# A change to a kernel

A Trainium2 kernel in raw Bass. Each change is traced through the code before it is run; then its result is given, and at the end why.

## The inputs

From the reference program:

~~~python
kernel_name = 'mk_conv_seq_d4_conv_nhwc128_7061f4'
~~~

The reference program's inputs, by name, type and shape:

~~~text
x: float32 [4, 64, 64, 128]
L0_conv_ln1_w: float32 [128]
L0_conv_ln1_b: float32 [128]
L0_conv_in_proj_w: float32 [128, 512]
L0_conv_conv_w: float32 [256, 1, 3, 3]
L0_conv_conv_b: float32 [256]
L0_conv_x_proj_w: float32 [4, 40, 256]
L0_conv_dt_w: float32 [4, 256, 8]
L0_conv_dt_b: float32 [4, 256]
L0_conv_A_log: float32 [1024, 16]
L0_conv_Ds: float32 [1024]
L0_conv_onorm_w: float32 [256]
L0_conv_onorm_b: float32 [256]
L0_conv_out_proj_w: float32 [256, 128]
L0_conv_ln2_w: float32 [128]
L0_conv_ln2_b: float32 [128]
L0_conv_fc1_w: float32 [128, 512]
L0_conv_fc1_b: float32 [512]
L0_conv_fc2_w: float32 [512, 128]
L0_conv_fc2_b: float32 [128]
L1_conv_norm1_w: float32 [128]
L1_conv_norm1_b: float32 [128]
L1_conv_in_proj_w: float32 [512, 128]
L1_conv_conv_w: float32 [256, 1, 3, 3]
L1_conv_conv_b: float32 [256]
L1_conv_x_proj_w: float32 [4, 40, 256]
L1_conv_dt_projs_w: float32 [4, 256, 8]
L1_conv_dt_projs_b: float32 [4, 256]
L1_conv_A_logs: float32 [1024, 16]
L1_conv_Ds: float32 [1024]
L1_conv_out_norm_w: float32 [256]
L1_conv_out_norm_b: float32 [256]
L1_conv_out_proj_w: float32 [128, 256]
L1_conv_norm2_w: float32 [128]
L1_conv_norm2_b: float32 [128]
L1_conv_fc1_w: float32 [512, 128]
L1_conv_fc1_b: float32 [512]
L1_conv_fc2_w: float32 [128, 512]
L1_conv_fc2_b: float32 [128]
L2_conv_ln1_scale: float32 [128]
L2_conv_ln1_bias: float32 [128]
L2_conv_w1: float32 [128, 256]
L2_conv_b1: float32 [256]
L2_conv_wdw: float32 [256]
L2_conv_bdw: float32 [256]
L2_conv_wse: float32 [128, 128]
L2_conv_bse: float32 [128]
L2_conv_w2: float32 [128, 128]
L2_conv_b2: float32 [128]
L2_conv_ln2_scale: float32 [128]
L2_conv_ln2_bias: float32 [128]
L2_conv_wf1: float32 [128, 256]
L2_conv_bf1: float32 [256]
L2_conv_wf2: float32 [128, 128]
L2_conv_bf2: float32 [128]
L2_conv_beta: float32 [1, 1, 1, 128]
L2_conv_gamma: float32 [1, 1, 1, 128]
L3_conv_norm1_w: float32 [128]
L3_conv_norm1_b: float32 [128]
L3_conv_in_proj_w: float32 [512, 128]
L3_conv_conv_w: float32 [256, 1, 3, 3]
L3_conv_conv_b: float32 [256]
L3_conv_x_proj_w: float32 [4, 40, 256]
L3_conv_dt_projs_w: float32 [4, 256, 8]
L3_conv_dt_projs_b: float32 [4, 256]
L3_conv_A_logs: float32 [1024, 16]
L3_conv_Ds: float32 [1024]
L3_conv_out_norm_w: float32 [256]
L3_conv_out_norm_b: float32 [256]
L3_conv_out_proj_w: float32 [128, 256]
L3_conv_norm2_w: float32 [128]
L3_conv_norm2_b: float32 [128]
L3_conv_fc1_w: float32 [512, 128]
L3_conv_fc1_b: float32 [512]
L3_conv_fc2_w: float32 [128, 512]
L3_conv_fc2_b: float32 [128]
~~~

## The kernel

This version passes the check below. Parts that the changes do not touch are left out, as marked.

~~~python
from contextlib import ExitStack
import numpy as np
import concourse.bass as bass
from concourse import mybir
F32 = mybir.dt.float32
BF16 = mybir.dt.bfloat16
ALU = mybir.AluOpType
ACT = mybir.ActivationFunctionType
AX_X = mybir.AxisListType.X
P = 128
NB, HW, C = 4, 64, 128
L = HW * HW
DH = 2
N, R, K = 16, 8, 4
CH = 512
NCH = L // CH
ROWS = CH // HW
PW = HW + 2
FF = 4
DIRS = (0, 2, 1, 3)
STEPS = N * NCH * K
CHUNKS = NCH * K
RING = 4
LAG = 3
PE_SLOTS = {0: "project", 3: "step0", 5: "step1"}
ACT_SLOTS = {1: ("raw",), 2: ("hi",), 4: ("abs0", "relu0"), 5: ("exp0",), 6: ("abs1", "relu1"), 7: ("exp1",),
             8: ("log0",), 9: ("log1",), 10: ("mid",)}
DVE_SLOTS = {4: "rest", 8: "round", 12: "low", 13: "delta", 14: "input"}
POOL_SLOTS = {8: "error", 10: "log1p"}
MERGE = 2
LN_EXP = "natural_log_exp_and_others"
DT0 = 32
V_COLS = {}
# ... lines 34 to 40 left out
VW = _at
G_COLS = {}
# ... lines 43 to 48 left out
GW = _at
K_ID, K_128, K_256, K_EPS5, K_EPS6, K_ROW = 0, P, 2 * P, 3 * P, 3 * P + 1, 3 * P + 2
KW = 3 * P + 3
def program(nc, x_in, consts, sel_in, w0, w1, wg, w3, out):
    ctx = ExitStack()
    with ctx:
        def sb(name, shape, dt=F32):
            return ctx.enter_context(nc.sbuf_tensor(name, shape, dt))
        def sem(name):
            return ctx.enter_context(nc.semaphore(name))
        layers = [("scan", w0, ACT.Gelu), ("scan", w1, ACT.Gelu_apprx_tanh), ("gated", wg, None),
                  ("scan", w3, ACT.Gelu_apprx_tanh)]
        hidden = [nc.dram_tensor(f"hidden{i}", [NB, P, L], F32).ap() for i in range(3)]
        gates = nc.dram_tensor("gates", [P, DH, L], F32).ap()
        sources = [x_in, *hidden]
        targets = [*hidden, out]
        X0 = sb("X0", [P, DH, L])
        X1 = sb("X1", [P, DH, L])
        YP = sb("YP", [P, DH * PW * PW])
        W = sb("W", [P, VW])
        KC = sb("KC", [P, KW])
        SEL = sb("SEL", [P, 2 * N, P], BF16)
        ANEG = sb("ANEG", [P, K * DH * N])
        DTOT = sb("DTOT", [P, DH])
        SMALL = sb("SMALL", [P, 16])
        WK = sb("WK", [P, 12 * 2 * CH])
        HC = sb("HC", [P, RING, DH, CH])
        CS = sb("CS", [P, RING, CH])
        DIAG = CS[:, :, :].rearrange("p s (t c) -> p (s t) c", c=P)
        PARTS = sb("PARTS", [P, 2, CH], BF16)
        RAW = sb("RAW", [P, CH])
        CARRY = sb("CARRY", [P, N, DH])
        ZERO = sb("ZERO", [P, DH])
        PS = ctx.enter_context(nc.psum_tensor("PS", [P, 8, CH], F32))
        def work(i):
            return WK[:, 2 * CH * i:2 * CH * (i + 1)].rearrange("p (h l) -> p h l", h=DH)
        DELTA = [work(0), work(1)]
        DX = [work(2), work(3)]
        EXPV, LOGV = work(4), work(5)
        DBX = [work(6), work(7)]
        HS = [work(8 + i) for i in range(RING)]
        ROUND = DX
        PAD = YP[:, :].rearrange("p (h r c) -> p h r c", h=DH, r=PW)
        Y = YP[:, 0:DH * L].rearrange("p (h l) -> p h l", h=DH)
        YT = YP[:, 0:DH * L].rearrange("p (h r c) -> p h c r", h=DH, r=HW)
        SQ8 = WK[:, 0:NCH * 2 * CH].rearrange("p (t h l) -> p t h l", t=NCH, h=DH)
        SQ4 = WK[:, 0:L].rearrange("p (t l) -> p t l", t=NCH)
        RSTD = WK[:, 2 * L:3 * L].rearrange("p (t l) -> p t l", t=NCH)
        GL = WK[:, 0:2 * FF * CH].rearrange("p (s f l) -> p s f l", s=2, f=FF)
        OT = WK[:, 4 * CH * FF:4 * CH * FF + 2 * CH].rearrange("p (s l) -> p s l", s=2)
        SZT = [work(0), work(1)]
        XI, XN = X1[:, 0, :], X1[:, 1, :]
        YB, DAB, BB, CB, PB = PS[:, 0:2], PS[:, 2:4], PS[:, 4:6], PS[:, 6], PS[:, 7]
        ident, ones128, ones256 = KC[:, K_ID:K_ID + P], KC[:, K_128:K_128 + P], KC[:, K_256:K_256 + P]
        def col(i):
            return KC[:, i:i + 1]
        def wv(name, a=0, n=None):
            lo, hi = V_COLS[name]
            return W[:, lo + a:hi if n is None else lo + a + n]
        def wg_(name, a=0, n=None):
            lo, hi = G_COLS[name]
            return W[:, lo + a:hi if n is None else lo + a + n]
        def tok(t):
            return slice(t * CH, (t + 1) * CH)
        def both(ap):
            return ap.rearrange("p (o l) -> p o l", o=1).to_broadcast([P, DH, CH])
# ... lines 115 to 129 left out
        class Image:
            def __init__(self, layer, b):
                self.layer, self.b = layer, b
                self.scan_layer = {0: 0, 1: 1, 3: 2}.get(layer, 0)
            def all(self, per):
                return self.b * per + self.layer * NB * per
            def scan(self, per):
                return self.b * per + self.scan_layer * NB * per
            def own(self, per):
                return self.b * per
        class Chunk:
            def __init__(self, img, ki, j):
                self.k = DIRS[ki]
                self.o, self.back = self.k % 2, self.k // 2
                self.pos = j * -1 + (NCH - 1) if self.back else j
                self.i = img.scan(CHUNKS) + ki * NCH + j
                self.step = img.scan(STEPS) + (ki * NCH + j) * N
                self.X = X1 if self.o else X0
                self.turned = img.scan(DH) + DH
            def tokens(self):
                if isinstance(self.pos, int):
                    return slice(self.pos * CH, (self.pos + 1) * CH)
                return bass.ds(self.pos * CH, CH)
            def last(self):
                return 0 if self.back else CH - 1
            def run(self, ap):
                return ap[:, ::-1] if self.back else ap
            def out(self):
                if not self.o:
                    return Y[:, :, self.tokens()], YB
                cols = (slice(self.pos * ROWS, (self.pos + 1) * ROWS) if isinstance(self.pos, int)
                        else bass.ds(self.pos * ROWS, ROWS))
                return YT[:, :, cols, :], YB.rearrange("p h (c r) -> p h c r", r=HW)
        def scans(engine, img, body):
            for ki in range(K):
                before = Chunk(img, ki - 1, NCH - 1) if ki else None
                after = Chunk(img, ki + 1, 0) if ki + 1 < K else None
                body(Chunk(img, ki, 0), before, Chunk(img, ki, 1), 0)
                with engine.Fori(0, NCH // 2 - 1) as j:
                    for u in (1, 2):
                        body(Chunk(img, ki, 2 * j + u), Chunk(img, ki, 2 * j + (u - 1)),
                             Chunk(img, ki, 2 * j + (u + 1)), u % 2)
                body(Chunk(img, ki, NCH - 1), Chunk(img, ki, NCH - 2), after, 1)
        block = ctx.enter_context(nc.Block())
        @block.sync
        def _(sp):
            sp.dma_start(KC[:, :], consts).then_inc(s["consts_loaded"], 16)
            sp.dma_start(SEL[:, :, :], sel_in).then_inc(s["consts_loaded"], 16)
            for layer, (kind, weights, _) in enumerate(layers):
                if layer:
                    for q in range(2):
                        sp.wait_ge(s[f"out_stored{q}"], 16 * layer * NB * NCH // 2)
                sp.dma_start(W[:, 0:VW if kind == "scan" else GW], weights).then_inc(s["weights_loaded"], 16)
                src, dst = sources[layer], targets[layer]
                with sp.Fori(0, NB) as b:
                    img = Image(layer, b)
                    sp.dma_start(XI, src[bass.ds(b, 1)].rearrange("o p l -> p (o l)")).then_inc(s["x_loaded"], 16)
                    if kind == "scan":
# ... lines 188 to 190 left out
                        for q in range(2):
                            sp.wait_ge(s[f"gate_stored{q}"], (img.scan(NCH // 2) + NCH // 2) * 16)
                        sp.wait_ge(s["y_merged"], img.scan(CHUNKS) + 2 * NCH)
                        sp.dma_start(X0[:, :, :], gates).then_inc(s["gates_loaded"], 16)
                        sp.wait_ge(s["y_merged"], img.scan(CHUNKS) + CHUNKS)
                        sp.dma_start(XI, src[bass.ds(b, 1)].rearrange("o p l -> p (o l)")).then_inc(s["residual_loaded"], 16)
                    for t in range(NCH):
# ... lines 198 to 203 left out
        def _(pe):
            def layernorm(img, which, ready, per, count):
                base = img.all(2 * NCH) + which * NCH
                for t in range(NCH):
                    pe.wait_ge(s[ready], per + count(t))
                    pe.matmul(PS[:, t], ones128, XI[:, tok(t)], start=True, stop=True).then_inc(s["ln_mean"], 1)
                for t in range(NCH):
                    pe.wait_ge(s["ln_sq"], base + (t + 1))
                    pe.matmul(PS[:, t], ones128, SQ4[:, t], start=True, stop=True).then_inc(s["ln_var"], 1)
            def project(nxt):
                for h in range(DH):
                    mm = pe.matmul(PB, wv("x_proj", (nxt.k * DH + h) * P, P), nxt.X[:, h, nxt.tokens()],
                                   start=(h == 0), stop=(h == 1))
                mm.then_inc(s["proj_ready"], 1)
            def prepare(nxt, op):
                if op == "project":
                    project(nxt)
                if op == "step0":
                    pe.wait_ge(s["raw_ready"], nxt.i + 1)
                    step_size(nxt, 0)
                if op == "step1":
                    pe.wait_ge(s["v_used"], nxt.i * DH + 1)
                    step_size(nxt, 1)
            def step_size(nxt, h):
                pe.matmul(PB, wv("dt_w", (nxt.k * DH + h) * P, P)[DT0:DT0 + R + 1], RAW[DT0:DT0 + R + 1],
                          start=True, stop=True).then_inc(s["v_ready"], 1)
            def spread(bank, row, parity):
                return pe.matmul(bank, SEL[:, row], PARTS[:, parity], start=True, stop=True)
            def sum_states(n, half_bank, slot):
                for h in range(DH):
                    mm = pe.matmul(half_bank[:, h], ident, HC[:, slot, h], start=(n == 0), stop=(n == N - 1))
                mm.then_inc(s["ysum_done"], 1)
            def chunk(c, prev, nxt, par):
                for n in range(N):
                    st = c.step + n
                    if n + 2 < N or nxt:
                        pe.wait_ge(s["input_ready"], st + 1)
                        if n + 2 == N:
                            pe.wait_ge(s["parts_ready"], c.i + 2)
                        m = (n + 2) % N
                        spread(BB[:, n % 2], m, par if n + 2 < N else 1 - par).then_inc(s["b_ready"], 1)
                    if n + 1 < N or nxt:
                        pe.wait_ge(s["c_copied"], st + 1)
                        m = (n + 1) % N
                        spread(CB, N + m, par if n + 1 < N else 1 - par).then_inc(s["c_ready"], 1)
                    if n >= LAG or prev:
                        pe.wait_ge(s["readout_ready"], st - (LAG - 1))
                        if n == LAG and prev:
                            pe.wait_ge(s["y_merged"], c.i)
                        sum_states((n - LAG) % N, YB, (n - LAG) % RING)
                    if nxt and n in PE_SLOTS:
                        if PE_SLOTS[n] == "project":
                            if nxt.o and not c.o:
                                pe.wait_ge(s["turned"], c.turned)
                            pe.wait_ge(s["v_used"], c.i * DH + DH)
                        prepare(nxt, PE_SLOTS[n])
            pe.wait_ge(s["consts_loaded"], 32)
            for layer, (kind, _, _) in enumerate(layers):
                pe.wait_ge(s["weights_loaded"], 16 * (layer + 1))
                with pe.Fori(0, NB) as b:
                    img = Image(layer, b)
                    layernorm(img, 0, "x_loaded", img.all(16) + 16, lambda t: 0)
                    ln0 = img.all(2 * NCH)
                    if kind == "scan":
                        a = img.scan(NCH)
                        for t in range(NCH):
# ... lines 270 to 275 left out
                            for e in range(4):
                                mm = pe.matmul(PS[:, 4 * (t % 2) + e], wv("in_proj", e * C, C), XN[:, tok(t)],
                                               start=True, stop=True)
                                if e == 1:
                                    mm.then_inc(s["xx_ready"], 1)
                            mm.then_inc(s["z_ready"], 1)
                        pe.wait_ge(s["padded"], a + NCH)
                        pe.wait_ge(s["gate_ready"], a + NCH)
                        pe.wait_ge(s["border_zero"], img.scan(1) + 1)
                        pe.wait_ge(s["diagonals"], img.scan(1) + 1)
                        for t in range(NCH):
                            for tap in range(9):
                                dy, dx = divmod(tap, 3)
                                mm = pe.matmul(PS[:, t], DIAG[:, tap],
                                               PAD[:, 0, ROWS * t + dy:ROWS * (t + 1) + dy, dx:dx + HW],
                                               start=(tap == 0), stop=(tap == 8))
                            mm.then_inc(s["conv0_ready"], 1)
                        first = Chunk(img, 0, 0)
                        pe.wait_ge(s["x_half0"], a + NCH)
                        pe.wait_ge(s["x_half1"], img.scan(2) + 2)
                        for op in PE_SLOTS.values():
                            prepare(first, op)
                        pe.wait_ge(s["parts_ready"], first.i + 1)
                        spread(BB[:, 0], 0, 0).then_inc(s["b_ready"], 1)
                        spread(BB[:, 1], 1, 0).then_inc(s["b_ready"], 1)
                        spread(CB, N, 0).then_inc(s["c_ready"], 1)
                        scans(pe, img, chunk)
                        end = img.scan(STEPS) + STEPS
                        for n in range(N - LAG, N):
                            pe.wait_ge(s["readout_ready"], end - (N - 1 - n))
                            sum_states(n, YB, n % RING)
                        pe.wait_ge(s["y_merged"], img.scan(CHUNKS) + CHUNKS)
                        for t in range(NCH):
                            for h in range(DH):
                                mm = pe.matmul(PS[:, t], ones256, Y[:, h, tok(t)], start=(h == 0), stop=(h == 1))
                            mm.then_inc(s["on_mean"], 1)
                        for t in range(NCH):
                            pe.wait_ge(s["on_sq"], a + (t + 1))
                            for h in range(DH):
                                mm = pe.matmul(PS[:, t], ones256, SQ8[:, t, h], start=(h == 0), stop=(h == 1))
                            mm.then_inc(s["on_var"], 1)
                        for t in range(NCH):
                            pe.wait_ge(s["gated"], a + (t + 1))
                            for h in range(DH):
                                mm = pe.matmul(PS[:, t], wv("out_proj", h * C, C), Y[:, h, tok(t)],
                                               start=(h == 0), stop=(h == 1))
                            mm.then_inc(s["oproj"], 1)
                        layernorm(img, 1, "res_done", a, lambda t: t + 1)
                        ln1 = img.all(2 * NCH) + NCH
                        pe.wait_ge(s["ln_log"], ln1 + NCH)
                        def fc2(t):
                            pe.wait_ge(s["gelu_done"], img.scan(2 * NCH) + (2 * t + 2))
                            if t >= 2:
                                pe.wait_ge(s["out_ready"], img.all(NCH) + (t - 1))
                            for f in range(FF):
                                mm = pe.matmul(PS[:, 6 + t % 2], wv("fc2", f * C, C), GL[:, t % 2, f],
                                               start=(f == 0), stop=(f == FF - 1))
                            mm.then_inc(s["fc2_done"], 1)
                        for t in range(NCH):
                            pe.wait_ge(s["ln_out"], ln1 + (t + 1))
# ... lines 336 to 346 left out
                    else:
# ... lines 348 to 366 left out
                        def wf2(t):
                            pe.wait_ge(s["g_c"], g + (t + 1))
                            if t >= 2:
                                pe.wait_ge(s["g_o"], g + (t - 1))
                            pe.matmul(PS[:, 6 + t % 2], wg_("wf2"), GL[:, t % 2, 1], start=True, stop=True).then_inc(s["g_wf2"], 1)
                        for t in range(NCH):
                            pe.wait_ge(s["ln_out"], ln1 + (t + 1))
                            if t >= 3:
                                pe.wait_ge(s["g_c"], g + (t - 2))
                            for e in range(2):
                                mm = pe.matmul(PS[:, 2 * (t % 3) + e], wg_("wf1", e * C, C), XN[:, tok(t)],
                                               start=True, stop=True)
                            mm.then_inc(s["g_wf1"], 1)
                            if t:
                                wf2(t - 1)
                        wf2(NCH - 1)
        @block.vector
        def _(dve):
            def layernorm(img, which, w, bias):
                base = img.all(2 * NCH) + which * NCH
                for t in range(NCH):
                    dve.wait_ge(s["ln_mean"], base + (t + 1))
                    dve.tensor_tensor(XN[:, tok(t)], XI[:, tok(t)], PS[:, t], ALU.subtract).then_inc(s["ln_cent"], 1)
                for t in range(NCH):
                    dve.wait_ge(s["ln_rstd"], base + (t + 1))
                    dve.tensor_tensor(XN[:, tok(t)], XN[:, tok(t)], RSTD[:, t], ALU.mult).then_inc(s["ln_norm"], 1)
                    dve.wait_ge(s["ln_norm"], base + (t + 1))
                    dve.tensor_scalar(XN[:, tok(t)], XN[:, tok(t)], w, bias, ALU.mult, ALU.add).then_inc(s["ln_out"], 1)
            def prepare(nxt, par, op):
                i = nxt.i
                if op == "rest":
                    dve.wait_ge(s["hi_ready"], i + 1)
                    dve.tensor_tensor(RAW[64:128], RAW[64:128], PARTS[64:128, par], ALU.subtract)\
                       .then_inc(s["rest_ready"], 1)
                if op == "low":
                    dve.wait_ge(s["mid_ready"], i + 1)
                    dve.tensor_tensor(PARTS[96:128, par], RAW[96:128], PARTS[96:128, par], ALU.subtract)\
                       .then_inc(s["parts_ready"], 1)
                if op == "round":
                    dve.wait_ge(s["e_ready"], i * DH + DH)
                    dve.tensor_scalar(ROUND[par], EXPV, 1.0, -1.0, ALU.add, ALU.add).then_inc(s["round_ready"], 1)
                if op == "delta":
                    dve.wait_ge(s["log1p_ready"], i + 1)
                    dve.tensor_tensor(DELTA[par], DELTA[par], LOGV, ALU.add).then_inc(s["delta_ready"], 1)
                if op == "input":
                    dve.wait_ge(s["delta_ready"], i + 1)
                    dve.tensor_tensor(DX[par], DELTA[par], nxt.X[:, :, nxt.tokens()], ALU.mult).then_inc(s["dx_ready"], 1)
            def scan_input(st, slot, par):
                dve.wait_ge(s["b_ready"], st + 1)
                dve.tensor_tensor(DBX[slot], DX[par], both(BB[:, slot]), ALU.mult).then_inc(s["input_ready"], 1)
            def merge(c, first):
                dve.wait_ge(s["ysum_done"], c.step + N)
                to, sums = c.out()
                if first:
                    for h in range(DH):
                        ins = dve.scalar_tensor_tensor(to[:, h], c.X[:, h, c.tokens()], DTOT[:, h:h + 1], sums[:, h],
                                                       ALU.mult, ALU.add)
                else:
                    for h in range(DH):
                        ins = dve.tensor_tensor(to[:, h], to[:, h], sums[:, h], ALU.add)
                ins.then_inc(s["y_merged"], 1)
            def chunk(c, prev, nxt, par):
                for n in range(N):
                    st = c.step + n
                    if n + 1 < N or nxt:
                        if n + 1 == N:
                            dve.wait_ge(s["dx_ready"], nxt.i + 1)
                        if prev or n >= 1:
                            dve.wait_ge(s["state_ready"], st * DH)
                        scan_input(st + 1, (n + 1) % 2, par if n + 1 < N else 1 - par)
                    dve.wait_ge(s["input_ready"], st + 1)
                    if prev or n >= 4:
                        dve.wait_ge(s["carry_ready"], st - 3)
                        dve.wait_ge(s["readout_ready"], st - 3)
                    for h in range(DH):
                        dve.wait_ge(s["decay_ready"], st * DH + (h + 1))
                        dve.tensor_tensor_scan(c.run(HS[n % RING][:, h]), c.run(DAB[:, h]), c.run(DBX[n % 2][:, h]),
                                               CARRY[:, n, h:h + 1], ALU.mult, ALU.add).then_inc(s["state_ready"], 1)
                    if n == MERGE and prev:
                        merge(prev, prev.k == DIRS[0])
                    if nxt and n in DVE_SLOTS:
                        prepare(nxt, 1 - par, DVE_SLOTS[n])
            dve.memset(ZERO[:, :], 0.0).then_inc(s["carry_cleared"], 1)
            dve.memset(CARRY[:, :, :], 0.0).then_inc(s["carry_cleared"], 1)
            dve.wait_ge(s["consts_loaded"], 32)
            for layer, (kind, _, _) in enumerate(layers):
                dve.wait_ge(s["weights_loaded"], 16 * (layer + 1))
                lay = Image(layer, 0)
                if kind == "scan":
                    dve.tensor_reduce(DTOT[:, :], wv("Ds").rearrange("p (k h) -> p h k", h=DH), AX_X, ALU.add)\
                       .then_inc(s["derived"], 1)
                    dve.wait_ge(s["a_exp"], lay.scan_layer + 1)
                    dve.tensor_scalar(ANEG[:, :], ANEG[:, :], -1.0, None, ALU.mult).then_inc(s["derived"], 0 + 1)
                else:
                    dve.tensor_tensor(SMALL[:, 0:2], wg_("b1"), wg_("wdw"), ALU.mult).then_inc(s["g_small"], 1)
                    dve.wait_ge(s["g_small"], 1)
                    dve.tensor_tensor(SMALL[:, 0:2], SMALL[:, 0:2], wg_("bdw"), ALU.add)
                    dve.tensor_tensor(SMALL[:, 2:3], wg_("beta"), wg_("b2"), ALU.mult)
                    dve.tensor_tensor(SMALL[:, 3:4], wg_("gamma"), wg_("bf2"), ALU.mult).then_inc(s["g_small"], 1)
                with dve.Fori(0, NB) as b:
                    img = Image(layer, b)
                    layernorm_w = wv if kind == "scan" else wg_
                    if kind == "scan":
# ... lines 470 to 472 left out
                        for tap in range(9):
                            ins = dve.tensor_scalar(DIAG[:, tap], ident, wv("conv_w", tap, 1), None, ALU.mult)
                        ins.then_inc(s["diagonals"], 1)
                    layernorm(img, 0, layernorm_w("ln1_w"), layernorm_w("ln1_b"))
                    if kind == "scan":
# ... lines 478 to 486 left out
                        for tap in range(9):
# ... lines 488 to 493 left out
                            else:
                                ins = dve.tensor_scalar(conv, window, w, None, ALU.mult)
                            ins.then_inc(s["taps_done"], 1)
                        first = Chunk(img, 0, 0)
                        dve.wait_ge(s["x_half0"], a + NCH)
                        dve.wait_ge(s["x_half1"], img.scan(2) + 2)
                        for h in range(DH):
                            dve.tensor_copy(X1[:, h].rearrange("p (c r) -> p c r", r=HW),
                                            X0[:, h].rearrange("p (r c) -> p c r", c=HW)).then_inc(s["turned"], 1)
                        for op in DVE_SLOTS.values():
                            prepare(first, 0, op)
                        dve.wait_ge(s["dx_ready"], first.i + 1)
                        scan_input(first.step, 0, 0)
                        scans(dve, img, chunk)
                        merge(Chunk(img, K - 1, NCH - 1), False)
                        dve.wait_ge(s["y_merged"], img.scan(CHUNKS) + CHUNKS)
                        for t in range(NCH):
                            dve.wait_ge(s["on_mean"], a + (t + 1))
# ... lines 512 to 518 left out
                        for t in range(NCH):
                            dve.wait_ge(s["oproj"], a + (t + 1))
                            dve.tensor_tensor(XI[:, tok(t)], XI[:, tok(t)], PS[:, t], ALU.add).then_inc(s["res_done"], 1)
                        layernorm(img, 1, wv("ln2_w"), wv("ln2_b"))
                        for t in range(NCH):
# ... lines 524 to 526 left out
                            dve.scalar_tensor_tensor(OT[:, t % 2], PS[:, 6 + t % 2], wv("fc2_b"), XI[:, tok(t)],
                                                     ALU.add, ALU.add).then_inc(s["out_ready"], 1)
                    else:
                        g = img.own(NCH)
# ... lines 531 to 534 left out
                        dve.wait_ge(s["g_mult"], g + NCH)
                        dve.tensor_reduce(SMALL[:, 8:9], X0[:, 0], AX_X, ALU.add).then_inc(s["g_gap"], 1)
                        dve.wait_ge(s["g_att"], img.own(1) + 1)
                        dve.tensor_scalar(DIAG[:, 0], wg_("w2"), SMALL[:, 9:10], None, ALU.mult).then_inc(s["g_w2s"], 1)
                        for t in range(NCH):
                            dve.wait_ge(s["g_scaled"], g + (t + 1))
                            dve.tensor_tensor(XI[:, tok(t)], XI[:, tok(t)], X0[:, 1, tok(t)], ALU.add).then_inc(s["g_res"], 1)
                        layernorm(img, 1, wg_("ln2_w"), wg_("ln2_b"))
                        def result(t):
                            dve.wait_ge(s["g_o"], g + (t + 1))
                            if t >= 2:
                                dve.wait_ge(s[f"out_stored{t % 2}"], (img.all(NCH // 2) + t // 2) * 16)
                            dve.tensor_tensor(OT[:, t % 2], GL[:, t % 2, 2], XI[:, tok(t)], ALU.add).then_inc(s["out_ready"], 1)
                        for t in range(NCH):
                            dve.wait_ge(s["g_c1"], g + (t + 1))
                            if t >= 2:
                                dve.wait_ge(s["g_wf2"], g + (t - 1))
                            dve.scalar_tensor_tensor(GL[:, t % 2, 1], PS[:, 2 * (t % 3) + 1], wg_("bf1", 1, 1), GL[:, t % 2, 0],
                                                     ALU.add, ALU.mult).then_inc(s["g_c"], 1)
                            if t:
                                result(t - 1)
                        result(NCH - 1)
        @block.scalar
        def _(act):
            def layernorm(img, which, eps):
                base = img.all(2 * NCH) + which * NCH
                act.preload_act_table_set(LN_EXP)
                for t in range(NCH):
                    act.wait_ge(s["ln_cent"], base + (t + 1))
                    act.activation(SQ4[:, t], XN[:, tok(t)], ACT.Square).then_inc(s["ln_sq"], 1)
                for t in range(NCH):
                    act.wait_ge(s["ln_var"], base + (t + 1))
                    act.activation(RSTD[:, t], PS[:, t], ACT.Ln, bias=col(eps)).then_inc(s["ln_log"], 1)
                    act.wait_ge(s["ln_log"], base + (t + 1))
                    act.activation(RSTD[:, t], RSTD[:, t], ACT.Exp, scale=-0.5).then_inc(s["ln_rstd"], 1)
            def prepare(i, par, op, first=False):
                if op == "raw":
                    act.wait_ge(s["proj_ready"], i + 1)
                    if not first:
                        act.wait_ge(s["parts_ready"], i)
                    act.activation(RAW[:, :], PB, ACT.Identity, bias=col(K_ROW)).then_inc(s["raw_ready"], 1)
                if op == "hi":
                    act.wait_ge(s["raw_ready"], i + 1)
                    act.activation(PARTS[:, par], RAW[:, :], ACT.Copy).then_inc(s["hi_ready"], 1)
                if op == "mid":
                    act.wait_ge(s["rest_ready"], i + 1)
                    act.activation(PARTS[64:128, par], RAW[64:128], ACT.Copy).then_inc(s["mid_ready"], 1)
                h = 1 if op.endswith("1") else 0
                if op in ("abs0", "abs1"):
                    act.wait_ge(s["v_ready"], i * DH + (h + 1))
                    if h == 0 and not first:
                        act.wait_ge(s["log1p_ready"], i)
                    act.activation(EXPV[:, h], PB, ACT.Abs).then_inc(s["abs_done"], 1)
                if op in ("relu0", "relu1"):
                    act.activation(DELTA[par][:, h], PB, ACT.Relu).then_inc(s["v_used"], 1)
                if op in ("exp0", "exp1"):
                    act.wait_ge(s["abs_done"], i * DH + (h + 1))
                    act.activation(EXPV[:, h], EXPV[:, h], ACT.Exp, scale=-1.0).then_inc(s["e_ready"], 1)
                if op in ("log0", "log1"):
                    act.wait_ge(s["e_ready"], i * DH + (h + 1))
                    act.activation(LOGV[:, h], EXPV[:, h], ACT.Ln, bias=1.0).then_inc(s["ln_ready"], 1)
            def save(c, n, last_chunk):
                source = ZERO[:, :] if last_chunk else HS[n % RING][:, :, c.last()]
                act.activation(CARRY[:, n], source, ACT.Copy).then_inc(s["carry_ready"], 1)
            def chunk(c, prev, nxt, par):
                final = nxt is None or nxt.k != c.k
                for n in range(N):
                    st = c.step + n
                    if n == 0:
                        act.wait_ge(s["delta_ready"], c.i + 1)
                    for h in range(DH):
                        if prev or n:
                            act.wait_ge(s["state_ready"], st * DH + (h - 1))
                        a = (c.k * DH + h) * N + n
                        act.activation(DAB[:, h], DELTA[par][:, h], ACT.Exp, scale=ANEG[:, a:a + 1])\
                           .then_inc(s["decay_ready"], 1)
                    act.wait_ge(s["c_ready"], st + 1)
                    if prev or n >= RING:
                        act.wait_ge(s["readout_ready"], st - (RING - 1))
                    act.activation(CS[:, n % RING], CB, ACT.Copy).then_inc(s["c_copied"], 1)
                    if n:
                        save(c, n - 1, final)
                    elif prev:
                        save(prev, N - 1, prev.k != c.k)
                    if nxt:
                        for op in ACT_SLOTS.get(n, ()):
                            prepare(nxt.i, 1 - par, op)
            act.wait_ge(s["consts_loaded"], 32)
            act.wait_ge(s["carry_cleared"], 2)
            for layer, (kind, _, gelu) in enumerate(layers):
                act.wait_ge(s["weights_loaded"], 16 * (layer + 1))
                lay = Image(layer, 0)
                if kind == "scan":
                    act.activation(ANEG[:, :], wv("A_log"), ACT.Exp).then_inc(s["a_exp"], 1)
                else:
                    act.wait_ge(s["g_small"], 2)
                with act.Fori(0, NB) as b:
                    img = Image(layer, b)
                    layernorm(img, 0, K_EPS5 if kind == "scan" else K_EPS6)
                    if kind == "scan":
# ... lines 635 to 654 left out
                        for n in sorted(ACT_SLOTS):
                            for op in ACT_SLOTS[n]:
                                prepare(first.i, 0, op, True)
                        act.wait_ge(s["derived"], img.scan_layer * 2 + 2)
                        scans(act, img, chunk)
                        end = img.scan(STEPS) + STEPS
                        act.wait_ge(s["state_ready"], end * DH)
                        save(Chunk(img, K - 1, NCH - 1), N - 1, True)
                        for t in range(NCH):
                            act.wait_ge(s["on_cent"], a + (t + 1))
                            act.activation(SQ8[:, t], Y[:, :, tok(t)], ACT.Square).then_inc(s["on_sq"], 1)
                        for t in range(NCH):
# ... lines 667 to 670 left out
                        for t in range(NCH):
                            act.wait_ge(s["on_norm"], a + (t + 1))
                            for h in range(DH):
                                ins = act.activation(Y[:, h, tok(t)], Y[:, h, tok(t)], ACT.Identity,
                                                     bias=wv("onorm_b", h, 1), scale=wv("onorm_w", h, 1))
                            ins.then_inc(s["on_aff"], 1)
                        layernorm(img, 1, K_EPS5)
                        for t in range(NCH):
                            if t >= 2:
                                act.wait_ge(s["fc2_done"], a + (t - 1))
                            for p in range(2):
                                act.wait_ge(s["fc1_done"], img.scan(2 * NCH) + (2 * t + p + 1))
                                for i in range(2):
                                    f = 2 * p + i
                                    ins = act.activation(GL[:, t % 2, f], PS[:, 2 * ((2 * t + p) % 3) + i], gelu,
                                                         bias=wv("fc1_b", f, 1))
                                ins.then_inc(s["gelu_done"], 1)
                    else:
                        g = img.own(NCH)
# ... lines 690 to 702 left out
                        def scaled(t):
                            act.wait_ge(s["g_wf2"], g + (t + 1))
                            if t >= 2:
                                act.wait_ge(s["out_ready"], img.all(NCH) + (t - 1))
                            act.activation(GL[:, t % 2, 2], PS[:, 6 + t % 2], ACT.Identity, bias=SMALL[:, 3:4], scale=wg_("gamma"))\
                               .then_inc(s["g_o"], 1)
# ... lines 709 to 719 left out
            def prepare(i, par, op):
                if op == "error":
                    pool.wait_ge(s["round_ready"], i + 1)
                    pool.tensor_tensor(ROUND[par], EXPV, ROUND[par], ALU.subtract).then_inc(s["err_ready"], 1)
                if op == "log1p":
                    pool.wait_ge(s["ln_ready"], i * DH + DH)
                    pool.wait_ge(s["err_ready"], i + 1)
                    pool.tensor_tensor(LOGV, LOGV, ROUND[par], ALU.add).then_inc(s["log1p_ready"], 1)
            def chunk(c, prev, nxt, par):
                for n in range(N):
                    st = c.step + n
                    pool.wait_ge(s["c_copied"], st + 1)
                    if prev or n >= RING:
                        pool.wait_ge(s["ysum_done"], st - (RING - 1))
                    pool.wait_ge(s["state_ready"], st * DH + DH)
                    pool.tensor_tensor(HC[:, n % RING], HS[n % RING], both(CS[:, n % RING]), ALU.mult).then_inc(s["readout_ready"], 1)
                    if nxt and n in POOL_SLOTS:
                        prepare(nxt.i, 1 - par, POOL_SLOTS[n])
# ... lines 738 to 750 left out
_V_NAMES = {0: ("ln1_w", "ln1_b", "dt_w", "dt_b", "A_log", "onorm_w", "onorm_b", "ln2_w", "ln2_b"),
            1: ("norm1_w", "norm1_b", "dt_projs_w", "dt_projs_b", "A_logs", "out_norm_w", "out_norm_b", "norm2_w", "norm2_b")}
def _cols(v):
    return np.ascontiguousarray(v.reshape(-1, P).T)
# ... lines 755 to 764 left out
    step = np.zeros((P, K, DH * P), np.float32)
# ... lines 766 to 779 left out
def _gated_weights(inputs):
    g = {n: inputs[f"L2_conv_{n}"] for n in ("w1", "wse", "w2", "wf1", "wf2", "b1", "wdw", "bdw", "bse", "b2", "bf1", "bf2",
                                             "beta", "gamma", "ln1_scale", "ln1_bias", "ln2_scale", "ln2_bias")}
    g.update(ln1_w=g["ln1_scale"], ln1_b=g["ln1_bias"], ln2_w=g["ln2_scale"], ln2_b=g["ln2_bias"])
    mats = ("w1", "wse", "w2", "wf1", "wf2")
    return np.ascontiguousarray(np.concatenate([g[n] if n in mats else _cols(g[n]) for n in G_COLS], axis=1))
def _constants():
    c = np.zeros((P, KW), np.float32)
    c[:, K_ID:K_ID + P] = np.eye(P)
    c[:, K_128:K_128 + P] = 1.0 / P
    c[:, K_256:K_256 + P] = 1.0 / (DH * P)
    c[:, K_EPS5], c[:, K_EPS6] = 1e-5, 1e-6
    c[DT0 + R, K_ROW] = 1.0
    sel = np.zeros((P, 2 * N, P), np.float32)
    for row in range(2 * N):
        for part in (0, 64, 96):
            sel[part + row, row, :] = 1.0
    return c, sel
def kernel(**inputs):
# ... lines 799 to 807 left out
    args = [nc.dram_tensor(n, a.shape, mybir.dt.from_np(a.dtype), kind="ExternalInput").ap() for n, a in arrays.items()]
    args.append(nc.dram_tensor("out_0", (NB, C, L), F32, kind="ExternalOutput").ap())
# ... lines 810 to 813 left out
~~~

## The check

Each version is built for the chip and then run in the instruction-level simulator with its race detector on. The run must end, and the outputs must be finite and agree with the reference within bounds. A version can fail by a data race, a semaphore race, a deadlock, NaN or inf, wrong values, a read of memory that it has not written, or a refusal by the build. The simulator fills memory that was never written with NaN and refuses most reads of bytes that still belong to an earlier tile. The race detector takes semaphore waits and drains, with what follows from them, as order. Queue order serves between TensorE's matmuls and transposes, except in the row-tile case below; on another engine it does not order a compute instruction's write after an earlier compute instruction's read, whatever the distance. It also counts as data races, when nothing orders them, two engines on one PSUM bank and 32-partition quadrant, reads included; two matmuls from different row tiles of one tiling mode into one bank and quadrant; and two Pool instructions in which different Q7 cores both read or both write the same 16 partitions, the cores being counted from each operand's start partition. A wait on an engine's compute instruction covers its earlier compute instructions. Most reads of SBUF or PSUM bytes last written under another tensor's name are refused, padding included.

## Change 1, to the kernel above

~~~diff
--- before.py
+++ after.py
@@ -22,12 +22,12 @@
 CHUNKS = NCH * K
 RING = 4
 LAG = 3
-PE_SLOTS = {0: "project", 3: "step0", 5: "step1"}
-ACT_SLOTS = {1: ("raw",), 2: ("hi",), 4: ("abs0", "relu0"), 5: ("exp0",), 6: ("abs1", "relu1"), 7: ("exp1",),
-             8: ("log0",), 9: ("log1",), 10: ("mid",)}
-DVE_SLOTS = {4: "rest", 8: "round", 12: "low", 13: "delta", 14: "input"}
-POOL_SLOTS = {8: "error", 10: "log1p"}
-MERGE = 2
+PE_SLOTS = {0: "project", 2: "rest", 6: "step0", 8: "step1"}
+ACT_SLOTS = {0: ("raw", "hi"), 2: ("mid",), 6: ("abs0", "relu0"), 7: ("exp0",), 8: ("abs1", "relu1"),
+             9: ("exp1", "log0"), 10: ("log1",)}
+DVE_SLOTS = {3: "low", 10: "round", 13: "delta", 14: "input"}
+POOL_SLOTS = {10: "error", 11: "log1p"}
+MERGE = 3
 LN_EXP = "natural_log_exp_and_others"
 DT0 = 32
 V_COLS = {}
@@ -70,6 +70,8 @@
         SEL = sb("SEL", [P, 2 * N, P], BF16)
         ANEG = sb("ANEG", [P, K * DH * N])
         DTOT = sb("DTOT", [P, DH])
+        DSUM = sb("DSUM", [P, DH, P])
+        MINUS = sb("MINUS", [P, P], BF16)
         SMALL = sb("SMALL", [P, 16])
         WK = sb("WK", [P, 12 * 2 * CH])
         HC = sb("HC", [P, RING, DH, CH])
@@ -156,10 +158,12 @@
                 return ap[:, ::-1] if self.back else ap
             def out(self):
                 if not self.o:
-                    return Y[:, :, self.tokens()], YB
+                    return Y[:, :, self.tokens()]
                 cols = (slice(self.pos * ROWS, (self.pos + 1) * ROWS) if isinstance(self.pos, int)
                         else bass.ds(self.pos * ROWS, ROWS))
-                return YT[:, :, cols, :], YB.rearrange("p h (c r) -> p h c r", r=HW)
+                return YT[:, :, cols, :]
+            def sums(self):
+                return YB.rearrange("p h (c r) -> p h c r", r=HW) if self.o else YB
         def scans(engine, img, body):
             for ki in range(K):
                 before = Chunk(img, ki - 1, NCH - 1) if ki else None
@@ -215,11 +219,15 @@
                     mm = pe.matmul(PB, wv("x_proj", (nxt.k * DH + h) * P, P), nxt.X[:, h, nxt.tokens()],
                                    start=(h == 0), stop=(h == 1))
                 mm.then_inc(s["proj_ready"], 1)
-            def prepare(nxt, op):
+            def prepare(nxt, par, op):
                 if op == "project":
                     project(nxt)
+                if op == "rest":
+                    pe.wait_ge(s["hi_ready"], nxt.i + 1)
+                    pe.matmul(PB, ident, RAW[:, :], start=True, stop=False)
+                    pe.matmul(PB, MINUS[:, :], PARTS[:, par], start=False, stop=True).then_inc(s["rest_ready"], 1)
                 if op == "step0":
-                    pe.wait_ge(s["raw_ready"], nxt.i + 1)
+                    pe.wait_ge(s["parts_ready"], nxt.i + 1)
                     step_size(nxt, 0)
                 if op == "step1":
                     pe.wait_ge(s["v_used"], nxt.i * DH + 1)
@@ -229,15 +237,21 @@
                           start=True, stop=True).then_inc(s["v_ready"], 1)
             def spread(bank, row, parity):
                 return pe.matmul(bank, SEL[:, row], PARTS[:, parity], start=True, stop=True)
-            def sum_states(n, half_bank, slot):
+            def sum_base(c, first):
                 for h in range(DH):
-                    mm = pe.matmul(half_bank[:, h], ident, HC[:, slot, h], start=(n == 0), stop=(n == N - 1))
+                    if first:
+                        pe.matmul(YB[:, h], DSUM[:, h], X0[:, h, c.tokens()], start=True, stop=False)
+                    else:
+                        pe.matmul(c.sums()[:, h], ident, c.out()[:, h], start=True, stop=False)
+            def sum_states(n, slot):
+                for h in range(DH):
+                    mm = pe.matmul(YB[:, h], ident, HC[:, slot, h], start=False, stop=(n == N - 1))
                 mm.then_inc(s["ysum_done"], 1)
             def chunk(c, prev, nxt, par):
                 for n in range(N):
                     st = c.step + n
                     if n + 2 < N or nxt:
-                        pe.wait_ge(s["input_ready"], st + 1)
+                        pe.wait_ge(s["input_ready"], st * DH + DH)
                         if n + 2 == N:
                             pe.wait_ge(s["parts_ready"], c.i + 2)
                         m = (n + 2) % N
@@ -247,19 +261,23 @@
                         m = (n + 1) % N
                         spread(CB, N + m, par if n + 1 < N else 1 - par).then_inc(s["c_ready"], 1)
                     if n >= LAG or prev:
+                        if n == LAG:
+                            if prev:
+                                pe.wait_ge(s["y_merged"], c.i)
+                            sum_base(c, c.k == DIRS[0])
                         pe.wait_ge(s["readout_ready"], st - (LAG - 1))
-                        if n == LAG and prev:
-                            pe.wait_ge(s["y_merged"], c.i)
-                        sum_states((n - LAG) % N, YB, (n - LAG) % RING)
+                        sum_states((n - LAG) % N, (n - LAG) % RING)
                     if nxt and n in PE_SLOTS:
                         if PE_SLOTS[n] == "project":
                             if nxt.o and not c.o:
                                 pe.wait_ge(s["turned"], c.turned)
                             pe.wait_ge(s["v_used"], c.i * DH + DH)
-                        prepare(nxt, PE_SLOTS[n])
+                        prepare(nxt, 1 - par, PE_SLOTS[n])
             pe.wait_ge(s["consts_loaded"], 32)
             for layer, (kind, _, _) in enumerate(layers):
                 pe.wait_ge(s["weights_loaded"], 16 * (layer + 1))
+                if kind == "scan":
+                    pe.wait_ge(s["derived"], Image(layer, 0).scan_layer * 5 + 5)
                 with pe.Fori(0, NB) as b:
                     img = Image(layer, b)
                     layernorm(img, 0, "x_loaded", img.all(16) + 16, lambda t: 0)
@@ -294,7 +312,7 @@
                         pe.wait_ge(s["x_half0"], a + NCH)
                         pe.wait_ge(s["x_half1"], img.scan(2) + 2)
                         for op in PE_SLOTS.values():
-                            prepare(first, op)
+                            prepare(first, 0, op)
                         pe.wait_ge(s["parts_ready"], first.i + 1)
                         spread(BB[:, 0], 0, 0).then_inc(s["b_ready"], 1)
                         spread(BB[:, 1], 1, 0).then_inc(s["b_ready"], 1)
@@ -303,7 +321,7 @@
                         end = img.scan(STEPS) + STEPS
                         for n in range(N - LAG, N):
                             pe.wait_ge(s["readout_ready"], end - (N - 1 - n))
-                            sum_states(n, YB, n % RING)
+                            sum_states(n, n % RING)
                         pe.wait_ge(s["y_merged"], img.scan(CHUNKS) + CHUNKS)
                         for t in range(NCH):
                             for h in range(DH):
@@ -394,13 +412,9 @@
                     dve.tensor_scalar(XN[:, tok(t)], XN[:, tok(t)], w, bias, ALU.mult, ALU.add).then_inc(s["ln_out"], 1)
             def prepare(nxt, par, op):
                 i = nxt.i
-                if op == "rest":
-                    dve.wait_ge(s["hi_ready"], i + 1)
-                    dve.tensor_tensor(RAW[64:128], RAW[64:128], PARTS[64:128, par], ALU.subtract)\
-                       .then_inc(s["rest_ready"], 1)
                 if op == "low":
                     dve.wait_ge(s["mid_ready"], i + 1)
-                    dve.tensor_tensor(PARTS[96:128, par], RAW[96:128], PARTS[96:128, par], ALU.subtract)\
+                    dve.tensor_tensor(PARTS[96:128, par], PB[96:128], PARTS[96:128, par], ALU.subtract)\
                        .then_inc(s["parts_ready"], 1)
                 if op == "round":
                     dve.wait_ge(s["e_ready"], i * DH + DH)
@@ -411,39 +425,27 @@
                 if op == "input":
                     dve.wait_ge(s["delta_ready"], i + 1)
                     dve.tensor_tensor(DX[par], DELTA[par], nxt.X[:, :, nxt.tokens()], ALU.mult).then_inc(s["dx_ready"], 1)
-            def scan_input(st, slot, par):
-                dve.wait_ge(s["b_ready"], st + 1)
-                dve.tensor_tensor(DBX[slot], DX[par], both(BB[:, slot]), ALU.mult).then_inc(s["input_ready"], 1)
-            def merge(c, first):
-                dve.wait_ge(s["ysum_done"], c.step + N)
-                to, sums = c.out()
-                if first:
-                    for h in range(DH):
-                        ins = dve.scalar_tensor_tensor(to[:, h], c.X[:, h, c.tokens()], DTOT[:, h:h + 1], sums[:, h],
-                                                       ALU.mult, ALU.add)
-                else:
-                    for h in range(DH):
-                        ins = dve.tensor_tensor(to[:, h], to[:, h], sums[:, h], ALU.add)
-                ins.then_inc(s["y_merged"], 1)
+            def scan_input(st, slot, par, h):
+                if h == 0:
+                    dve.wait_ge(s["b_ready"], st + 1)
+                dve.tensor_tensor(DBX[slot][:, h], DX[par][:, h], BB[:, slot], ALU.mult).then_inc(s["input_ready"], 1)
             def chunk(c, prev, nxt, par):
                 for n in range(N):
                     st = c.step + n
-                    if n + 1 < N or nxt:
-                        if n + 1 == N:
-                            dve.wait_ge(s["dx_ready"], nxt.i + 1)
-                        if prev or n >= 1:
-                            dve.wait_ge(s["state_ready"], st * DH)
-                        scan_input(st + 1, (n + 1) % 2, par if n + 1 < N else 1 - par)
-                    dve.wait_ge(s["input_ready"], st + 1)
-                    if prev or n >= 4:
-                        dve.wait_ge(s["carry_ready"], st - 3)
-                        dve.wait_ge(s["readout_ready"], st - 3)
                     for h in range(DH):
+                        if n + 1 < N or nxt:
+                            if n + 1 == N and h == 0:
+                                dve.wait_ge(s["dx_ready"], nxt.i + 1)
+                            if prev or n >= 1:
+                                dve.wait_ge(s["state_ready"], st * DH + (h - 1))
+                            scan_input(st + 1, (n + 1) % 2, par if n + 1 < N else 1 - par, h)
+                        dve.wait_ge(s["input_ready"], st * DH + (h + 1))
+                        if h == 0 and (prev or n >= RING):
+                            dve.wait_ge(s["carry_ready"], st - (RING - 1))
+                            dve.wait_ge(s["readout_ready"], st - (RING - 1))
                         dve.wait_ge(s["decay_ready"], st * DH + (h + 1))
                         dve.tensor_tensor_scan(c.run(HS[n % RING][:, h]), c.run(DAB[:, h]), c.run(DBX[n % 2][:, h]),
                                                CARRY[:, n, h:h + 1], ALU.mult, ALU.add).then_inc(s["state_ready"], 1)
-                    if n == MERGE and prev:
-                        merge(prev, prev.k == DIRS[0])
                     if nxt and n in DVE_SLOTS:
                         prepare(nxt, 1 - par, DVE_SLOTS[n])
             dve.memset(ZERO[:, :], 0.0).then_inc(s["carry_cleared"], 1)
@@ -456,7 +458,11 @@
                     dve.tensor_reduce(DTOT[:, :], wv("Ds").rearrange("p (k h) -> p h k", h=DH), AX_X, ALU.add)\
                        .then_inc(s["derived"], 1)
                     dve.wait_ge(s["a_exp"], lay.scan_layer + 1)
-                    dve.tensor_scalar(ANEG[:, :], ANEG[:, :], -1.0, None, ALU.mult).then_inc(s["derived"], 0 + 1)
+                    dve.tensor_scalar(ANEG[:, :], ANEG[:, :], -1.0, None, ALU.mult).then_inc(s["derived"], 1)
+                    dve.wait_ge(s["derived"], lay.scan_layer * 5 + 2)
+                    for h in range(DH):
+                        dve.tensor_scalar(DSUM[:, h], ident, DTOT[:, h:h + 1], None, ALU.mult).then_inc(s["derived"], 1)
+                    dve.tensor_scalar(MINUS[:, :], ident, -1.0, None, ALU.mult).then_inc(s["derived"], 1)
                 else:
                     dve.tensor_tensor(SMALL[:, 0:2], wg_("b1"), wg_("wdw"), ALU.mult).then_inc(s["g_small"], 1)
                     dve.wait_ge(s["g_small"], 1)
@@ -503,9 +509,9 @@
                         for op in DVE_SLOTS.values():
                             prepare(first, 0, op)
                         dve.wait_ge(s["dx_ready"], first.i + 1)
-                        scan_input(first.step, 0, 0)
+                        for h in range(DH):
+                            scan_input(first.step, 0, 0, h)
                         scans(dve, img, chunk)
-                        merge(Chunk(img, K - 1, NCH - 1), False)
                         dve.wait_ge(s["y_merged"], img.scan(CHUNKS) + CHUNKS)
                         for t in range(NCH):
                             dve.wait_ge(s["on_mean"], a + (t + 1))
@@ -570,15 +576,12 @@
             def prepare(i, par, op, first=False):
                 if op == "raw":
                     act.wait_ge(s["proj_ready"], i + 1)
-                    if not first:
-                        act.wait_ge(s["parts_ready"], i)
                     act.activation(RAW[:, :], PB, ACT.Identity, bias=col(K_ROW)).then_inc(s["raw_ready"], 1)
                 if op == "hi":
-                    act.wait_ge(s["raw_ready"], i + 1)
-                    act.activation(PARTS[:, par], RAW[:, :], ACT.Copy).then_inc(s["hi_ready"], 1)
+                    act.activation(PARTS[:, par], PB, ACT.Copy).then_inc(s["hi_ready"], 1)
                 if op == "mid":
                     act.wait_ge(s["rest_ready"], i + 1)
-                    act.activation(PARTS[64:128, par], RAW[64:128], ACT.Copy).then_inc(s["mid_ready"], 1)
+                    act.activation(PARTS[64:128, par], PB[64:128], ACT.Copy).then_inc(s["mid_ready"], 1)
                 h = 1 if op.endswith("1") else 0
                 if op in ("abs0", "abs1"):
                     act.wait_ge(s["v_ready"], i * DH + (h + 1))
@@ -596,6 +599,8 @@
             def save(c, n, last_chunk):
                 source = ZERO[:, :] if last_chunk else HS[n % RING][:, :, c.last()]
                 act.activation(CARRY[:, n], source, ACT.Copy).then_inc(s["carry_ready"], 1)
+            def take_sums(c):
+                act.activation(c.out(), c.sums(), ACT.Copy).then_inc(s["y_merged"], 1)
             def chunk(c, prev, nxt, par):
                 final = nxt is None or nxt.k != c.k
                 for n in range(N):
@@ -612,10 +617,14 @@
                     if prev or n >= RING:
                         act.wait_ge(s["readout_ready"], st - (RING - 1))
                     act.activation(CS[:, n % RING], CB, ACT.Copy).then_inc(s["c_copied"], 1)
+                    if n == MERGE and prev:
+                        act.wait_ge(s["ysum_done"], c.step)
                     if n:
                         save(c, n - 1, final)
                     elif prev:
                         save(prev, N - 1, prev.k != c.k)
+                    if n == MERGE and prev:
+                        take_sums(prev)
                     if nxt:
                         for op in ACT_SLOTS.get(n, ()):
                             prepare(nxt.i, 1 - par, op)
@@ -655,11 +664,13 @@
                         for n in sorted(ACT_SLOTS):
                             for op in ACT_SLOTS[n]:
                                 prepare(first.i, 0, op, True)
-                        act.wait_ge(s["derived"], img.scan_layer * 2 + 2)
+                        act.wait_ge(s["derived"], img.scan_layer * 5 + 5)
                         scans(act, img, chunk)
                         end = img.scan(STEPS) + STEPS
                         act.wait_ge(s["state_ready"], end * DH)
                         save(Chunk(img, K - 1, NCH - 1), N - 1, True)
+                        act.wait_ge(s["ysum_done"], end)
+                        take_sums(Chunk(img, K - 1, NCH - 1))
                         for t in range(NCH):
                             act.wait_ge(s["on_cent"], a + (t + 1))
                             act.activation(SQ8[:, t], Y[:, :, tok(t)], ACT.Square).then_inc(s["on_sq"], 1)
~~~

### Trace

1. Hunks in order.
 - Slot tables: PE gains `"rest"` at n=2, with step0/step1 at 6/8. ACT has raw+hi at 0 and mid at 2. DVE has low at 3, round at 10. Pool moves to 10/11. MERGE is 3.
 - New SBUF: `DSUM` (fp32) and `MINUS` (bf16).
 - `out()` is split into `out()` and `sums()`.
 - PE: `rest` is now two matmuls into PB (bank 7); step0 waits `parts_ready`; `sum_base` opens the YB group (banks 0, 1); `input_ready` counts by halves; PE waits `derived`.
 - DVE: `rest` and `merge` are removed; `low` reads PB; `scan_input` runs per half; `derived` rises by 5 per scan layer.
 - ACT: raw drops the `parts_ready` wait; hi and mid read PB; `take_sums` raises `y_merged`.

2. Space and new names. DSUM adds 1024 bytes and MINUS 256. The printed buffers come to about 188,700 bytes. W's width is left out; its printed uses suggest near 16 KB. That gives roughly 206,000 of about 212,800, with more than 5 KiB to spare. No new semaphore name appears. DVE writes both new buffers, and PE waits `derived` at `scan_layer * 5 + 5`. The increments are reduce 1, ANEG 1, DSUM 2, MINUS 1, which is 5. DVE itself waits `*5 + 2` before reading DTOT, so the reduce has landed.

3. Can the next scan layer overwrite DSUM or MINUS while PE still reads them? DVE waits `weights_loaded` for that layer, and SP issues that load only after all of the previous layer's `out_stored` increments. Those follow PE's last matmuls. The ACT wait moved to the same count of 5.

4. PB through one preparation (chunk c, nxt.i = c.i+1).
 - `project` waits `v_used` c.i*2+2, so relu1 of the last preparation has read PB.
 - raw waits `proj_ready`; hi follows on ACT and only reads PB.
 - `rest` waits `hi_ready` nxt.i+1, which covers raw as well, so PE overwrites PB after both reads and reads a finished RAW and PARTS.
 - mid waits `rest_ready`; `low` waits `mid_ready`; step0 waits `parts_ready` nxt.i+1, raised by `low`.
 - step1 waits relu0's `v_used`.
 
 No two engines can be on bank 7 at once. step0 uses nine rows at partition 32, a different row tile from `rest`; the `parts_ready` wait separates them, not queue order alone.

5. Does dropping raw's `parts_ready` wait expose RAW? Its readers are now PE's rest, step0 and step1 only, all before `project` on PE, and raw waits `proj_ready`. PARTS[1-par], rewritten by hi at n=0, was last read by the previous chunk's spread at n=14, also before `project`. Closed by `act.wait_ge(s["proj_ready"], i + 1)`.

6. Values of the split. hi omits the bias `col(K_ROW)`. That column is 1 only at row 40, and SEL picks rows 0–31, 64–95 and 96–127, so row 40 never contributes. `rest` computes ident·RAW − PARTS, first matmul `start=True`, second `start=False`, both over the whole bank. Operand dtypes pair fp32/fp32 and bf16/bf16. mid rounds rows 64–127, and `low` takes rest minus mid at 96–127. The three parts have the old meaning. `low` has one PSUM and one SBUF input, which the Trainium skill's PSUM page allows (at most one PSUM tensor input).

7. Half-step counts. Step st, half h brings `input_ready` to 2st+h+1, and the prologue issues both halves. First trip: st=0 gives waits 1 and 2; a middle step 37 gives 75 and 76; the last step of an image, 511, gives 1023 and 1024. PE overwrites `BB[:, n % 2]` after `st * DH + DH`, when both halves have read it. For a DBX rewrite, h=0 waits `state_ready` 2st−1, which is step st−1 half 0, exactly the earlier reader; h=1 waits 2st. ROUND aliases DX: round at n=10 rewrites the previous chunk's half, whose last scan_input was waited on through `input_ready` at n=15 of that chunk.

8. Is the YB accumulation sound? Per chunk, at n=3, `sum_base` uses `start=True` in banks 0 and 1 separately; sixteen `sum_states` follow with `start=False`, the last (index 15) at n=2 of the next chunk or in the tail. The Trainium skill's PSUM page says a first matmul clears its own bank, so the halves do not disturb each other. The transposed out view is [P,8,64] against YT's [P,8,64]; column c*64+r matches the later flat writes. For the first direction, DSUM·X0 equals the old DTOT multiply.

9. `take_sums` order. ACT at n=3 waits `ysum_done` c.step, which includes the previous chunk's index 15, then reads both banks and raises `y_merged`. PE's n=3 base waits `y_merged` c.i before overwriting YB. The first chunk of an image has no prev, and its banks were freed by the `x_half0` wait. The Y write follows PE's read of the same tokens through `ysum_done`. Could ACT overwrite PAD while DVE taps still read it? ACT has waited on `state_ready`, and those scans follow the taps on DVE. The operand has three free dimensions; reading several PSUM banks in one instruction is listed as allowed on trn2.

10. SP loads gates into X0 at `y_merged` 2·NCH. The last X0 use is in direction index 1: PE projections are before `ysum_done`, and DVE's DX leads to scan, Pool readout, then `ysum_done`. `sum_base` reads X0 only in index 0. The moved increment still covers all readers. The same chain covers XI at CHUNKS.

11. Deadlock walk.
 - ACT n=0 waits for PE's `project`, which needs `c_copied` (raised earlier in ACT n=0) and old readouts.
 - ACT n=2 mid waits PE n=2, which needs DVE's n=1 inputs and hi from n=0.
 - DVE n=3 low waits ACT n=2.
 - ACT n=3 waits PE's sum at n=2, needing Pool's previous step 15 only.
 - PE n=3 waits ACT n=3, whose `c_copied` and `take_sums` need nothing from PE n=3.
 - PE n=6 step0 needs DVE n=3; abs0 is ACT n=6; step1 at 8 needs relu0.
 - exp1 at 9 precedes round at 10, Pool 10/11, delta 13.
 
 Every edge points back.

12. Image end. The tail sums raise `ysum_done` to end; ACT has waited `state_ready` end*2, then takes the last sums. PE's on_mean, reusing all eight banks, waits that `y_merged`, which covers ACT directly and DVE through the state wait. LOGV, EXPV and DELTA keep `delta_ready`, `log1p_ready` and `e_ready` guards under the new slots; log0 after exp1 waits only exp0's half, which is what it reads.

13. No fault follows from the printed lines. The riskiest access is `sum_base` overwriting YB and reading Y while ACT drains the previous sums; `pe.wait_ge(s["y_merged"], c.i)` closes it. The remaining doubt lies in left-out waits and W's exact size. A pass is forecast.

Verdict before the run: it passes the check (chance of passing: 87 in 100).

### Result

The version passed the check.

## Why change 1 passed

A near version failed with a data race:

~~~text
PsumBankConflict: PSUM bank conflict (core 0): PE WRITE(PS) and the earlier Activation READ(PS) both use PSUM bank 7, partitions 0-31, and nothing orders them: the earlier instruction is Activation instruction #45 and engine PE is only synchronized with Activation instructions through #44.
Prior Instruction I-35028 : ACT Activation out=[dt.bfloat16@PARTS_set:[[1024, 128], [1, 512]]] in=[dt.float32@PS_set+3584:[[4096, 128], [1, 512]], 0, 1, 0] func=ActivationFunctionType.Copy  update:S[hi_ready]++1
[cut]
~~~

From that version to this one:

~~~diff
--- before.py
+++ after.py
@@ -224,7 +224,6 @@
                     project(nxt)
                 if op == "rest":
-                    pe.wait_ge(s["raw_ready"], nxt.i + 1)
+                    pe.wait_ge(s["hi_ready"], nxt.i + 1)
                     pe.matmul(PB, ident, RAW[:, :], start=True, stop=False)
-                    pe.wait_ge(s["hi_ready"], nxt.i + 1)
                     pe.matmul(PB, MINUS[:, :], PARTS[:, par], start=False, stop=True).then_inc(s["rest_ready"], 1)
                 if op == "step0":
~~~

The tightest place is bank 7 (`PB`). The change makes ACT read it twice: `raw` copies it to `RAW`, then `hi` copies `PB` to `PARTS`. PE then overwrites it with `pe.matmul(PB, ident, RAW[:, :], start=True, stop=False)`. The line that keeps this right is `pe.wait_ge(s["hi_ready"], nxt.i + 1)` before that matmul. A wait on an ACT instruction covers ACT's earlier ones, so `raw` is covered too.

The near version put only `raw_ready` before the first matmul and took `hi_ready` after it. Its message names an ACT Copy reading `PS_set+3584` (7 × 512, bank 7), updating `hi_ready`, as Activation #45, with PE synchronized only through #44. That is the `hi` read; the PE write is likely the `ident` matmul, whose operand `RAW` was ready while its output bank was still being read.

In the kernel before the change `hi` read `RAW`, so `raw_ready` before `step0` was enough for `PB`.

The deciding rule, that two engines may not use one bank and quadrant unordered, comes from the check and the message. The Trainium skill's PSUM page agrees: a TensorE write against a ScalarE read collides. A run of either version on the chip: not run.

The trace in hindsight. The forecast was right. Step 4 decided it: it found that `rest` waits `hi_ready`, "which covers `raw` as well", before PE overwrites `PB`. That is exactly the access that raced in the near version, though step 13 named `sum_base` as the riskiest.

Step 11 has a false "only": the sum at n=2 is "needing Pool's previous step 15 only". PE's earlier waits at n=2 also need `input_ready` at `st * DH + DH` and `c_copied` at `st + 1`; both come from earlier work, so no cycle arises.

Step 2 guessed W's size, and step 9 took the freeing of banks 0 and 1 from `x_half0`, whose increments are left out. The pass settles both for the simulator.

To carry over. When a change makes a second instruction read a PSUM bank directly instead of an SBUF copy, check that the next matmul into that bank waits for the last reader, not just for the copy it consumes.
